# A change to a kernel

A Trainium2 kernel in raw Bass for eight cores. Each change is traced through the code before it is run; then its result is given, and at the end why.

## The inputs

From the reference program:

~~~python
kernel_name = 'mk_sandwich_d1_jaxref_1024_bdba94'
def setup_inputs(seed: int = 0):
    np.random.seed(seed)
    _w = jnp.asarray
    def _L0_attn_setup():
        import jax, jax.numpy as jnp
        import numpy as np
        B, S, H = (8, 2048, 1024)
        key = jax.random.key(seed)
        k1, k2, k3 = jax.random.split(key, 3)
        x = jax.random.normal(k1, (B, S, H), dtype=jnp.float32)
        W_qkv = jax.random.normal(k2, (3 * H, H), dtype=jnp.float32) / np.sqrt(H)
        W_out = jax.random.normal(k3, (H, H), dtype=jnp.float32) / np.sqrt(H)
        return {'x': x, 'W_qkv': W_qkv, 'W_out': W_out}
    _L0_attn_in = _L0_attn_setup()
    def _L0_ffn_setup():
        import jax, jax.numpy as jnp
        import numpy as np
        NUM_EXPERTS = 8
        TOP_K = 2
        key = jax.random.key(seed)
        ks = jax.random.split(key, 4)
        B, S, H, F = (4, 4096, 1024, 4096)
        x = jax.random.normal(ks[0], (B, S, H), dtype=jnp.float32)
        router_w = jax.random.normal(ks[1], (H, NUM_EXPERTS), dtype=jnp.float32) * 0.02
        w1 = jax.random.normal(ks[2], (H, F), dtype=jnp.float32) * 0.02
        b1 = jnp.zeros((F,), dtype=jnp.float32)
        w2 = jax.random.normal(ks[3], (F, H), dtype=jnp.float32) * 0.02
        b2 = jnp.zeros((H,), dtype=jnp.float32)
        return {'x': x, 'router_w': router_w, 'w1': w1, 'b1': b1, 'w2': w2, 'b2': b2}
    _L0_ffn_in = _L0_ffn_setup()
    _d = {
        "L0_attn_x": _L0_attn_in["x"],
        "L0_attn_W_qkv": _L0_attn_in["W_qkv"],
        "L0_attn_W_out": _L0_attn_in["W_out"],
        "L0_ffn_router_w": _L0_ffn_in["router_w"],
        "L0_ffn_w1": _L0_ffn_in["w1"],
        "L0_ffn_b1": _L0_ffn_in["b1"],
        "L0_ffn_w2": _L0_ffn_in["w2"],
        "L0_ffn_b2": _L0_ffn_in["b2"],
    }
    _x0 = _d["L0_attn_x"]
    _d["L0_attn_x"] = jax.random.normal(jax.random.fold_in(jax.random.key(seed), 1), (4, 4096, 1024), dtype=_x0.dtype)
    del _x0
    return _d
~~~

## The kernel

This version passes the check below. Parts that the changes do not touch are left out, as marked.

~~~python
import numpy as np
import ml_dtypes
import concourse.bass as bass
import concourse.mybir as mybir
from concourse.bass_utils import run_bass_kernel_spmd
F32 = mybir.dt.float32
BF16 = mybir.dt.bfloat16
AF = mybir.ActivationFunctionType
ALU = mybir.AluOpType
AX = mybir.AxisListType.X
H = 1024
HC = 8
TQ = 2048
NQT = 16
# ... lines 15 to 19 left out
KB = 1024
RT = 20
NJ = 16
NG = 8
NS = 8
# ... lines 25 to 40 left out
def js(g):
    return JO0 if g == 0 else list(range(NJ))
def fpos(g, fc):
    return g * NFC + fcs(g).index(fc)
def pair_items():
    items = [("s", 8 * g + s) for g in range(2) for s in range(NS)]
    for g in range(1, NG - 1):
# ... lines 48 to 51 left out
        items += [("s", n + s) for s in range(5, NS)]
# ... lines 53 to 56 left out
def build_program():
    nc = bass.Bass("TRN2", target_bir_lowering=False)
    def dram(name, shape, dt, kind="ExternalInput"):
        return nc.dram_tensor(name, shape, dt, kind=kind).ap()
    xo = dram("xo", [TQ, H], F32)
    xr = dram("xr", [TQ, H], F32)
    wq = dram("wq", [H, H], F32)
    wk = dram("wk", [2, 4, 128, H], F32)
    wv = dram("wv", [H, H], F32)
    wo = dram("wo", [H, H], F32)
    w1 = dram("w1", [H, FF], F32)
    w2 = dram("w2", [FF, H], F32)
    b1r = dram("b1r", [128, 32], F32)
    b2t = dram("b2t", [128, H], F32)
# ... lines 71 to 77 stand in the diff
    nc.alloc_sbuf_tensor("arena", [128, 212800], mybir.dt.uint8)
    base = nc.sbuf_base - 212800
    def at(name, cols, dt, off):
        return nc.alloc_sbuf_tensor_at(name, [128, cols], dt,
                                       offset=base + off)
    R1, R2 = 0, 64 * KB
    T1, T2, AM, BM = 128 * KB, 144 * KB, 160 * KB, 176 * KB
    ST, QT, SM = 192 * KB, 196 * KB, 204 * KB
    xnT = at("xnT", HC * TKV, BF16, R1)
    xn = at("xn", NKT * H, BF16, R2)
    wqb = at("wqb", HC * H, BF16, T1)
    wkb = at("wkb", HC * H, BF16, T2)
    wqf = at("wqf", HC * H, F32, R1)
    wkf = at("wkf", HC * H, F32, R1 + 32 * KB)
# ... lines 92 to 112 stand in the diff
    x2T = at("x2T", HC * 512, BF16, QT)
    hx = [at("hxa", 8 * 1792, BF16, R1 + 48 * KB),
          at("hxb", 8 * 1792, BF16, AM)]
    wr = [at(f"wr{n}", 8 * 512, BF16, R2 + 16 * KB + n * 8 * KB)
          for n in range(6)]
    wx = [at(f"wx{n}", 8 * 512, BF16, R1 + n * 8 * KB) for n in range(4)]
    x2r = [at("x2r0", H, F32, R1 + 76 * KB), at("x2r1", H, F32, AM + 28 * KB)]
    x2l = [at(f"x2l{p}", H, F32, R1 + 32 * KB + p * 4 * KB) for p in range(2)]
    yt = [at(f"yt{k}", H, F32, T1 + k * 4 * KB) for k in range(4)]
    b2b = at("b2b", H, F32, ST)
    small = [SM]
    def sm(name, cols, dt=F32):
        t = at(name, cols, dt, small[0])
        small[0] += (cols * (4 if dt is F32 else 2) + 31) // 32 * 32
# ... lines 127 to 131 left out
    dg = at("dg", 256, BF16, small[0])
# ... lines 133 to 167 left out
    pAll = nc.alloc_psum_tensor("pAll", [128, 4096], F32)
    bank = [pAll[:, b * 512:(b + 1) * 512] for b in range(8)]
    pair = [pAll[:, b * 1024:(b + 1) * 1024] for b in range(4)]
    tbank = [pAll[:, b * 512:(b + 1) * 512].bitcast(BF16) for b in range(8)]
    by4 = lambda a: a.rearrange("p (c q) -> p c q", c=4)
    held = []
    def sem(name):
        s = nc.alloc_semaphore(name)
        held.append(s)
        return s
    def sems(name, n):
        return [sem(f"{name}{i}") for i in range(n)]
    id_in, b_in, rw_in = (sem(n) for n in ("id_in", "b_in", "rw_in"))
    wq_in = sems("wq_in", HC)
# ... lines 182 to 188 stand in the diff
    w1_in = sems("w1_in", 8)
    w2_in = sems("w2_in", 6)
    wx_in = sems("wx_in", 2)
    x2T_in = sem("x2T_in")
    x2r_in = sems("x2r_in", 2)
    y_out = sems("y_out", 4)
    yl_out = sem("yl_out")
    am_mm, xt_mm, q_mm, b_mm = (sem(n) for n in ("am_mm", "xt_mm", "q_mm",
                                                 "b_mm"))
    s_mm, ctx_mm, o_mm = sem("s_mm"), sem("ctx_mm"), sem("o_mm")
    mt_mm, mb_mm, zz_mm, tx_mm = (sem(n) for n in ("mt_mm", "mb_mm", "zz_mm",
                                                   "tx_mm"))
    f1_mm, rt_mm, f2_mm = sem("f1_mm"), sem("rt_mm"), sem("f2_mm")
    ws_v, hs_v, ev_v, yl_v = (sem(n) for n in ("ws_v", "hs_v", "ev_v",
                                               "yl_v"))
    wq_a, wq_v, wk_v, wk1_a, wk1_v = (sem(n) for n in (
        "wq_a", "wq_v", "wk_v", "wk1_a", "wk1_v"))
    const_v = sem("const_v")
    am_a, am_v, bm_a, bm_v = (sem(n) for n in ("am_a", "am_v", "bm_a", "bm_v"))
    xst_v, xag_v, xnm_v, xln_v, xln_a = (sem(n) for n in (
        "xst_v", "xag_v", "xnm_v", "xln_v", "xln_a"))
    xrs_a, xT_a, xT_v, q_a, q_v = (sem(n) for n in (
        "xrs_a", "xT_a", "xT_v", "q_a", "q_v"))
    mx_v, sb_v, exp_a, md_v = (sem(n) for n in ("mx_v", "sb_v", "exp_a",
                                                "md_v"))
    fs_v, fe_a, pb_v, z_g, ez_a = (sem(n) for n in ("fs_v", "fe_a", "pb_v",
                                                    "z_g", "ez_a"))
    cx_a, cx_v, tc_a = sem("cx_a"), sem("cx_v"), sem("tc_a")
    l1st_v, l1ag_v, l1rs_a, l1nm_v = (sem(n) for n in (
        "l1st_v", "l1ag_v", "l1rs_a", "l1nm_v"))
    l2st_v, l2ag_v, l2rs_a, l2nm_v = (sem(n) for n in (
        "l2st_v", "l2ag_v", "l2rs_a", "l2nm_v"))
    l1ve_v, l1rs_g, l2ve_v, l2rs_g = (sem(n) for n in (
        "l1ve_v", "l1rs_g", "l2ve_v", "l2rs_g"))
    xm_a, x2_v, xnb_a = sem("xm_a"), sem("x2_v"), sem("xnb_a")
    h1_a, rl_v, re_g, rc_v, s2_v = (sem(n) for n in ("h1_a", "rl_v", "re_g",
                                                     "rc_v", "s2_v"))
    yst_v, yag_v, yve_v, yrs_g, ynm_v, ym_a, y_v = (
        sem(n) for n in ("yst_v", "yag_v", "yve_v", "yrs_g", "ynm_v", "ym_a",
# ... lines 228 to 238 left out
    def wait_w2(e, g, b, h):
        if g == 3 and b >= 5:
            e.wait_ge(wx_in[b - 5], 32)
        else:
            e.wait_ge(w2_in[(7 * g + b) % 3 * 2 + h],
# ... lines 244 to 256 stand in the diff
        if t >= 12:
            return pair[(0, 1, 3, 2)[t - 12]]
        return pair[ITEMS.index(("o", t)) % 2]
    def x2_bank(t):
        return (5, 4, 6, 7)[t - 12] if t >= 12 else 5 + t % 2
# ... lines 262 to 270 stand in the diff
        return {11: (16,), 12: (17,), 13: (18, 19), 14: (20, 21, 22),
                15: (23, 24, 25)}.get(k, (k + 5,) if 3 <= k <= 10 else ())
    def normed(e, t):
        if t % 2 == 0:
            e.wait_ge(xln_v, t // 2 + 1)
# ... lines 276 to 287 stand in the diff
        else:
            e.wait_ge(x2_out, 16 * t)
            e.wait_ge(xnb_a, t)
        e.dma_start(xf[:, :], xo[t * 128:(t + 1) * 128, :]
                    ).then_inc(xf_in, 16)
    def store_x2(e, t):
        e.wait_ge(x2_v, t + 1)
# ... lines 295 to 301 stand in the diff
        e.dma_start(x2T[:, p * 2048:(p + 1) * 2048].rearrange(
            "p (k f) -> p k f", k=2),
            xts[2 * p:2 * p + 2].rearrange("k p f -> p k f")
            ).then_inc(x2T_in, 16)
    def load_x2T(e, g):
        e.wait_ge(xt_out, 16 * (4 * g + 4))
        e.wait_ge(f1_mm, NFC * g)
        e.wait_ge(rt_mm, g)
        e.dma_start(x2T[:, :].rearrange("p (k f) -> p k f", k=4),
                    xts[4 * g:4 * g + 4].rearrange("k p f -> p k f")
                    ).then_inc(x2T_in, 16)
    def load_wq(e, c):
        e.dma_start(wqf[:, c * H:(c + 1) * H],
# ... lines 315 to 319 left out
    def prog_sync(e):
        for cp in range(4):
            load_wk(e, 0, cp)
            load_wq(e, 2 * cp)
            load_wq(e, 2 * cp + 1)
        for cp in range(4):
# ... lines 326 to 336 stand in the diff
            a = 2 * g - 2
            if g + 2 < NG:
                load_q(e, g + 2)
            if g == NG - 1:
# ... lines 341 to 354 left out
        e.wait_ge(ctx_mm, 8 * NG)
        e.wait_ge(z_g, 16 * NG)
# ... lines 357 to 359 left out
        for g in range(4):
            if g + 1 < 4:
                load_x2T(e, g + 1)
            for f in range(4 * g, 4 * g + 4):
                t = tile_of(f)
                if f == NQT - 1:
# ... lines 366 to 375 left out
    def load_w2g(e, j):
        if j == 0:
            e.wait_ge(b_mm, 16)
        else:
            e.wait_ge(ws_out, 16 * j)
        e.dma_start(ws[:, 0:2 * H].rearrange("p (r o) -> p r o", r=2),
                    w2[j * 256:(j + 1) * 256, :].rearrange(
                        "(r p) o -> p r o", p=128)).then_inc(w2g_in, 16)
    def store_ws(e, j):
        e.wait_ge(ws_v, j + 1)
        e.dma_start(w2s[:, :, j * 512:(j + 1) * 512].rearrange(
            "b p f -> p b f"),
            ws[:, :].rearrange("p (b f) -> p b f", b=7)).then_inc(ws_out, 16)
    def load_w1(e, n):
# ... lines 390 to 396 stand in the diff
            e.dma_start(w1h[n][:, :].rearrange("p (k f) -> p k f", k=8),
                        w1[:, n * 512:(n + 1) * 512].rearrange(
                            "(k p) f -> p k f", p=128)).then_inc(w1_in[n], 16)
            return
        m, k = n // 2, n % 2 * 4
        e.dma_start(w1b[m][:, k * 1024:(k + 4) * 1024].rearrange(
            "p (k f) -> p k f", k=4),
            w1[k * 128:(k + 4) * 128, m * 1024:(m + 1) * 1024].rearrange(
                "(k p) f -> p k f", p=128)).then_inc(w1_in[n], 16)
    def load_w2(e, g, b, h):
# ... lines 407 to 414 left out
        if n < 3:
            e.wait_ge(ctx_mm, 8 * NG)
# ... lines 417 to 430 left out
    def load_x2r(e, f):
# ... lines 432 to 440 left out
        if f % 4 == 0:
            e.wait_ge(x2_out, 16 * NQT)
            e.wait_ge(ctx_mm, 8 * NG)
# ... lines 444 to 449 left out
    def load_keys(e, t, src):
        row = (t % NQT) * 128
# ... lines 452 to 455 left out
    def add_z(e, g, s):
# ... lines 457 to 459 left out
        if s == 0:
            if g:
                e.wait_ge(z_g, 16 * g)
            e.tensor_tensor(zl[:, :], lo, hi, ALU.add).then_inc(z_g, 1)
            return
        e.wait_ge(z_g, n - 1)
        e.tensor_tensor(zl[:, :], zl[:, :], lo, ALU.add).then_inc(z_g, 1)
        e.wait_ge(z_g, n)
        e.tensor_tensor(zl[:, :], zl[:, :], hi, ALU.add).then_inc(z_g, 1)
    def fold_z(e, g):
        e.wait_ge(z_g, 16 * g + 15)
        if g:
# ... lines 472 to 477 stand in the diff
            load_keys(e, t, xo if t < NQT else xr)
        e.dma_start(rwb[:, :], rwr[:, :]).then_inc(rw_in, 16)
        e.wait_ge(am_mm, 16)
        for src, dst in ((wv, wvb), (wo, wob)):
            for c in range(0, HC, 2):
                e.dma_start(
                    dst[:, c * H:(c + 2) * H].rearrange("p (c o) -> p c o",
                                                        c=2),
# ... lines 486 to 504 stand in the diff
                        load_w1(e, 2)
                        load_w1(e, 3)
                    if s == 3:
                        rstd1_g(e, 12)
                        load_w1(e, 4)
                        load_w1(e, 5)
                    if s == 5:
# ... lines 512 to 524 stand in the diff
        for g in range(4):
            f = 4 * g
            e.wait_ge(rl_v, g + 1)
            e.tensor_tensor(rex[:, :], ebase[:, :], rl[:, :],
# ... lines 529 to 563 left out
    def cast_wk_a(e, cp):
        dst, src = wk_half(1, cp)
        e.wait_ge(wk_in[4 + cp], 16)
        e.copy(dst, src).then_inc(wk1_a, 1)
# ... lines 568 to 571 left out
    def cast_wq_a(e, c):
        cols = slice(c * H, c * H + 512)
        e.wait_ge(wq_in[c], 16)
        e.copy(wqb[:, cols], wqf[:, cols]).then_inc(wq_a, 1)
# ... lines 576 to 595 left out
    def copy_xT_v(e, t):
        e.wait_ge(xt_mm, t + 1)
        e.tensor_copy(xnT[:, :].rearrange("p (c t) -> p c t", t=TKV)[
            :, :, t * 128:(t + 1) * 128],
# ... lines 600 to 610 stand in the diff
        e.wait_ge(am_mm, 8 * half + i + 1)
        e.tensor_scalar(am[:, i * H + half * 512:i * H + (half + 1) * 512],
                        bank[i], 0.03125, None, ALU.mult).then_inc(am_v, 1)
    def copy_bm_v(e, n):
        hc = n // 2
        e.wait_ge(b_mm, n + 1)
        e.tensor_copy(bm[:, hc * H + 512:(hc + 1) * H],
                      bank[B_BANK[n]]).then_inc(bm_v, 1)
    def seg_max(e, g, s):
# ... lines 620 to 627 stand in the diff
        if s:
            e.wait_ge(mx_v, n)
            e.tensor_tensor(maxima(g, s), maxima(g, s), maxima(g, s - 1),
                            ALU.max).then_inc(mx_v, 1)
    def seg_sub(e, g, s):
        pr = ITEMS.index(("s", 8 * g + s)) % 2
        e.wait_ge(mx_v, 15 * g + 2 * s + 1)
        e.tensor_tensor(by4(pair[pr]), by4(pair[pr]),
                        maxima(g, s).unsqueeze(1).to_broadcast([128, 4, 256]),
                        ALU.subtract).then_inc(sb_v, 1)
    def segment(e, g, s):
        seg_max(e, g, s)
        seg_sub(e, g, s)
    def group_max(e, g):
        e.wait_ge(mt_mm, g + 1)
        e.tensor_reduce(mq[:, :], tbank[4][:, 0:256].rearrange(
            "p (t l) -> p t l", t=2), AX, ALU.max).then_inc(md_v, 1)
        e.wait_ge(md_v, 2 * g + 1)
        if g:
            e.wait_ge(mb_mm, g)
# ... lines 648 to 669 stand in the diff
        e.wait_ge(ctx_mm, 8 * g + 8)
        if g:
            e.wait_ge(o_mm, 2 * g)
        e.tensor_copy(cxT[:, 1024:2048], pair[3]).then_inc(cx_v, 1)
# ... lines 674 to 698 left out
    def norm1_add(e, i):
        p = i % 2
        e.wait_ge(xm_a, i + 1)
        e.scalar_tensor_tensor(xf[:, :], z_pair(i), rs1[:, p:p + 1], xf[:, :],
                               ALU.mult, ALU.add).then_inc(x2_v, 1)
# ... lines 704 to 725 left out
    def router_v(e, g):
# ... lines 727 to 729 left out
        wide = lambda a: a.unsqueeze(2).to_broadcast([128, 4, 8])
        lg, ex = v4(rl[:, :]), v4(rex[:, :])
        logits = v4(bank[b][:, 0:32])
# ... lines 733 to 767 left out
    def sum_w2_v(e, j):
        b = [ws[:, k * 512:(k + 1) * 512] for k in range(7)]
        e.wait_ge(w2g_in, 16 * (j + 1))
        e.tensor_tensor(b[4], b[0], b[3], ALU.add)
        e.tensor_tensor(b[5], b[2], b[3], ALU.add)
        e.tensor_tensor(b[6], b[0], b[1], ALU.add)
        e.tensor_tensor(b[1], b[1], b[3], ALU.subtract)
        e.tensor_tensor(b[2], b[2], b[0], ALU.subtract).then_inc(ws_v, 1)
    def sum_h_v(e, g, j):
        c = j % 8 * 1792
        s = lambda n, m=1: hx[j // 8][:, c + n * 256:c + (n + m) * 256]
        two = lambda a: a.rearrange("p (s t) -> p s t", s=2)
        e.wait_ge(h1_a, fpos(g, 2 * j + 1) + 1)
        e.tensor_tensor(two(s(4, 2)), two(s(0, 2)),
                        s(3).unsqueeze(1).to_broadcast([128, 2, 256]),
                        ALU.add)
        e.tensor_tensor(s(6), s(0), s(2), ALU.add).then_inc(hs_v, 1)
        e.wait_ge(hs_v, 2 * (g * NJ + js(g).index(j)) + 1)
        a11_a22 = hx[j // 8][:, c:c + 1024].rearrange(
            "p (s t) -> p s t", s=4)[:, 0:4:3]
        e.tensor_tensor(two(s(1, 2)), two(s(1, 2)), a11_a22,
                        ALU.subtract).then_inc(hs_v, 1)
    def gather_v(e, g, b, p):
        n = nth(g, b, p)
        z = bank[4 + n % 4]
        top, low = yt[p], yt[2 + p]
        lo, hi = slice(0, 512), slice(512, 1024)
        e.wait_ge(f2_mm, 2 * n + 2)
        if b == 0:
            if g == 0 and p == 0:
                e.wait_ge(b_in, 32)
                e.wait_ge(x2_out, 16 * NQT)
                e.wait_ge(xt_out, 16 * NQT)
            if g:
                e.wait_ge(y_out[2 + p], 16 * g)
            e.tensor_tensor(low[:, hi], z, b2b[:, hi],
                            ALU.add).then_inc(ev_v, 1)
        elif b == 1:
            e.tensor_tensor(low[:, lo], z, b2b[:, lo],
                            ALU.add).then_inc(ev_v, 1)
        elif b == 2:
# ... lines 809 to 814 left out
        elif b == 3:
# ... lines 816 to 819 left out
        elif b == 4:
# ... lines 821 to 824 left out
        elif b == 5:
# ... lines 826 to 832 left out
    def stats_y(e, g, b, p):
        k = (p, 2 + p)[b in (3, 6)]
        half = b in (2, 6)
        s = k * 12 + half * 6
# ... lines 837 to 843 stand in the diff
        e.wait_ge(yst_v, 8 * g + 4 + f % 4 + 1)
        e.bn_aggr(mvy[:, 2 * k:2 * k + 2],
                  sty[:, k * 12:k * 12 + 12]).then_inc(yag_v, 1)
        e.wait_ge(yag_v, f + 1)
        e.wait_ge(s2_v, g + 1)
# ... lines 849 to 854 stand in the diff
        e.wait_ge(ynm_v, 2 * f + 1)
        e.scalar_tensor_tensor(nmy[:, one], mvy[:, 2 * k:2 * k + 1], -1.0,
                               sr[:, one], ALU.mult,
                               ALU.mult).then_inc(ynm_v, 1)
    def finish_y(e, f):
        k = tile_of(f) % 4
        o = yt[k][:, :]
        e.wait_ge(ym_a, f + 1)
        e.scalar_tensor_tensor(o, o, sr[:, k:k + 1], residual(f)[:, :],
                               ALU.mult, ALU.add).then_inc(y_v, 1)
    def finish_last_v(e):
        f, k = NQT - 1, 3
# ... lines 867 to 878 left out
    def second_layer_v(e, g):
# ... lines 880 to 891 left out
        scale_y(e, f)
        gather_v(e, g, 6, 0)
        stats_y(e, g, 6, 0)
        scale_y(e, f + 1)
        finish_y(e, f)
# ... lines 897 to 900 left out
        scale_y(e, f + 2)
        finish_y(e, f + 1)
        gather_v(e, g, 6, 1)
        stats_y(e, g, 6, 1)
        if g < 3:
            scale_y(e, f + 3)
# ... lines 907 to 914 stand in the diff
        e.memset(eps[:, :], 1e-5).then_inc(const_v, 1)
        e.memset(mhalf[:, :], -0.5).then_inc(const_v, 1)
        e.memset(ebase[:, :], 2.718281828459045).then_inc(const_v, 1)
        for c in range(HC):
# ... lines 919 to 951 left out
        for s in range(6):
            segment(e, 0, s)
        copy_bm_v(e, 1)
        copy_bm_v(e, 3)
        segment(e, 0, 6)
        copy_bm_v(e, 5)
        segment(e, 0, 7)
        copy_bm_v(e, 7)
# ... lines 960 to 1033 stand in the diff
            norm1_shift(e, i)
            norm1_add(e, i)
            norm2_stats(e, i)
            norm2_shift(e, i)
        copy_ctx_v(e, g)
        for i in (14, 15):
            norm1_stats(e, i)
            norm1_shift(e, i)
            norm1_add(e, i)
# ... lines 1043 to 1066 left out
    def copy_xT(e, t):
        e.wait_ge(xt_mm, t + 1)
        e.copy(xnT[:, :].rearrange("p (c t) -> p c t", t=TKV)[
            :, :, t * 128:(t + 1) * 128],
            tbank[t if t < 4 else 4 + t % 4].rearrange(
# ... lines 1072 to 1081 stand in the diff
    def copy_am_a(e, half, i):
        e.wait_ge(am_mm, 8 * half + i + 1)
        e.mul(am[:, i * H + half * 512:i * H + (half + 1) * 512],
              bank[i], 0.03125).then_inc(am_a, 1)
    def copy_bm_a(e, n):
        hc = n // 2
        e.wait_ge(b_mm, n + 1)
        e.copy(bm[:, hc * H:hc * H + 512],
               bank[B_BANK[n]]).then_inc(bm_a, 1)
    def seg_exp(e, g, s):
# ... lines 1092 to 1102 stand in the diff
            m = n - 10
# ... lines 1104 to 1112 stand in the diff
        if g:
            e.wait_ge(o_mm, 2 * g)
        e.copy(cxT[:, 0:1024], pair[2]).then_inc(cx_a, 1)
    def square_z(e, g):
        q = g % 2 * 2
        e.wait_ge(zz_mm, g + 1)
        if g == NG - 1:
            e.wait_ge(l1ve_v, 2)
        e.activation(ez[:, q:q + 2], z_sums(g).rearrange(
            "p (t k) -> p t k", k=2)[:, :, 0], AF.Square,
# ... lines 1123 to 1131 stand in the diff
        r = rs1[:, p:p + 1]
        e.wait_ge(l1ag_v, i + 1)
        e.wait_ge(ez_a, i // 2 + 1)
        e.activation(r, mv1[:, 2 * p + 1:2 * p + 2], AF.Ln,
# ... lines 1136 to 1138 left out
    def norm1_a(e, i):
        p = i % 2
        e.wait_ge(l1nm_v, i + 1)
        e.wait_ge(xf_in, 16 * (i + 1))
# ... lines 1143 to 1149 left out
                     bias=eps[:, 0:1]).then_inc(l2rs_a, 1)
        e.wait_ge(l2rs_a, 2 * i + 1)
        e.activation(r, r, AF.Exp, scale=-0.5).then_inc(l2rs_a, 1)
    def norm2_a(e, i):
# ... lines 1154 to 1160 stand in the diff
    def gelu(e, g, fc):
        n = fpos(g, fc)
        b = (n + g + (n - g * NFC >= RT)) % 4
        e.wait_ge(f1_mm, n + 1)
        if n == 0:
            e.wait_ge(b_in, 16)
            e.wait_ge(s_mm, 8 * NG)
        if g == 0 and fc == 8:
            e.wait_ge(ctx_mm, 8 * NG)
        if g == 0 and fc == 16:
            e.wait_ge(o_mm, NQT)
            e.wait_ge(z_g, 16 * NG)
# ... lines 1173 to 1175 left out
        e.activation(hx[fc // 16][:, c:c + 512],
                     bank[b], AF.Gelu_apprx_tanh,
# ... lines 1178 to 1185 left out
    def finish_last_a(e):
        f, t, k = NQT - 1, NQT - 1, 3
# ... lines 1188 to 1194 left out
    def prog_scalar(e):
# ... lines 1196 to 1223 left out
        store_q(e, 3)
# ... lines 1225 to 1230 left out
        copy_bm_a(e, 2)
        seg_exp(e, 0, 6)
        copy_bm_a(e, 4)
        seg_exp(e, 0, 7)
# ... lines 1235 to 1259 stand in the diff
            seg_exp(e, g + 1, 2)
            norm2_rstd(e, a)
            norm2_a(e, a)
            seg_exp(e, g + 1, 3)
# ... lines 1264 to 1266 left out
            seg_exp(e, g + 1, 5)
            norm2_rstd(e, a + 1)
            norm2_a(e, a + 1)
            seg_exp(e, g + 1, 6)
# ... lines 1271 to 1281 stand in the diff
            norm1_a(e, i)
            norm2_a(e, i)
        copy_ctx_a(e, g)
        square_z(e, g)
# ... lines 1286 to 1295 stand in the diff
        norm1_a(e, 15)
        for n in range(13, 16):
            gelu(e, 0, FC0[n])
        norm2_a(e, 15)
        for n in range(16, 18):
            gelu(e, 0, FC0[n])
        copy_x2T(e, 14)
        for n in range(18, 20):
            gelu(e, 0, FC0[n])
        copy_x2T(e, 15)
# ... lines 1306 to 1319 left out
    def transpose_x(e, t):
# ... lines 1321 to 1324 left out
        elif t < 8:
            e.wait_ge((am_a, am_v)[t % 2], 8)
        elif t - 4 in BY_V:
# ... lines 1328 to 1330 left out
        for j in range(HC):
            ins = e.transpose(tbank[b][:, j * 128:(j + 1) * 128],
# ... lines 1333 to 1335 left out
    def project_q(e, g, j):
# ... lines 1337 to 1346 left out
        for i in range(HC):
            ins = e.matmul(
                bank[b], am[:, i * H + j * 128:i * H + (j + 1) * 128],
# ... lines 1350 to 1352 left out
    def form_b4(e):
        wait_keys(e, NKT - 1)
        for c in range(HC):
            if c % 2 == 0:
                e.wait_ge(vo_in[c // 2], 32)
            for n in range(4):
                hc, half = n // 2, n % 2
                ins = e.matmul(bank[B_BANK[n]],
# ... lines 1361 to 1366 left out
    def form_b(e, n):
# ... lines 1368 to 1370 left out
        for c in range(HC):
            ins = e.matmul(bank[B_BANK[n]],
# ... lines 1373 to 1381 left out
            e.wait_ge(q_v, 8)
            return
        was, m = ITEMS[r - 2]
        e.wait_ge(exp_a if was == "s" else x2_v, m + 1)
# ... lines 1386 to 1393 stand in the diff
        for c in range(4):
            k = (4 * s + c) * 128
# ... lines 1396 to 1402 stand in the diff
        e.wait_ge(mx_v, 15 * (g + 1))
        if g == 0:
            e.wait_ge(bm_v, 4)
        else:
            e.wait_ge(cx_a, g)
        for t in range(2):
            ins = e.transpose(tbank[4][:, t * 128:(t + 1) * 128],
                              maxima(g, NS - 1)[:, t * 128:(t + 1) * 128],
                              ident[:, :])
        ins.then_inc(mt_mm, 1)
    def share_max(e, g):
        e.wait_ge(md_v, 2 * g + 2)
        e.matmul(bank[4][:, 128:384], ones[:, :], dg[:, :], start=True,
                 stop=True).then_inc(mb_mm, 1)
    def sum_z(e, g):
        e.wait_ge(z_g, 16 * g + 16)
        if g == NG - 1:
            e.wait_ge(cx_a, NG)
        else:
            e.wait_ge(cx_v, g + 1)
        for t in range(2):
            ins = e.matmul(z_sums(g)[:, 2 * t:2 * t + 2],
                           zb[:, t * 128:(t + 1) * 128], ones[:, 0:2],
                           start=True, stop=True)
        ins.then_inc(zz_mm, 1)
# ... lines 1428 to 1439 stand in the diff
                e.wait_ge(tc_a, 2 * g - 2)
        for c in range(4):
            kb = 4 * s + c
            for h in range(HC):
                ins = e.matmul(
                    bank[4 + h // 2][:, h % 2 * 256:(h % 2 + 1) * 256],
# ... lines 1446 to 1450 left out
    def out_proj(e, t):
# ... lines 1452 to 1455 left out
        elif t < 14:
            e.wait_ge(h1_a, 2 * (t - 11))
        elif t == 15:
            e.wait_ge(ez_a, NG)
            e.wait_ge(tc_a, 14)
# ... lines 1461 to 1469 left out
    def transpose_x2(e, t):
# ... lines 1471 to 1473 left out
        elif t == 12:
            e.wait_ge(cx_a, NG)
        elif t == 13:
            e.wait_ge(ez_a, NG)
        else:
            e.wait_ge(x2_v, 15)
        for j in range(HC):
            ins = e.transpose(tbank[x2_bank(t)][:, j * 128:(j + 1) * 128],
                              xnb[t % 2][:, j * 128:(j + 1) * 128],
                              ident[:, :])
        ins.then_inc(tx_mm, 1)
    def ffn1(e, g, fc):
# ... lines 1486 to 1496 left out
        if n < 4:
            e.wait_ge(exp_a, 8 * NG - 1 + n // 2)
        elif n < 8:
# ... lines 1500 to 1502 left out
        for j in range(HC):
# ... lines 1504 to 1509 left out
            ins = e.matmul(bank[b].rearrange("p (k t) -> p k t", k=4), w,
# ... lines 1511 to 1520 left out
    def router(e, g):
# ... lines 1522 to 1525 left out
        for k in range(4):
            for j in range(HC):
                ins = e.matmul(
                    bank[n % 4][:, k * 8:(k + 1) * 8],
# ... lines 1530 to 1532 left out
    def ffn2(e, g, b, p):
        n = nth(g, b, p)
        if g == 0 and b == 0 and p == 0:
            e.wait_ge(tc_a, NQT)
            e.wait_ge(x2_v, NQT)
# ... lines 1538 to 1541 left out
        if b == 2 and p == 0:
            e.wait_ge(hs_v, 2 * NJ * (g + 1))
        mixed = g == 0 and b == 0 and p == 0
        for k, j in enumerate(js(0) if mixed else range(NJ)):
# ... lines 1546 to 1550 left out
            ins = e.matmul(bank[4 + n % 4], hx[j // 8][:, c:c + 128],
                           w2_half(g, b, j // 8)[:, j % 8 * 512:
                                                 (j % 8 + 1) * 512],
                           start=k == 0, stop=k == NJ - 1)
            if mixed and k == NJ - 1:
# ... lines 1556 to 1558 left out
    def prog_tensor(e):
        for c in range(HC):
            e.wait_ge(wk_v, c // 2 + 1)
            for i in range(HC):
# ... lines 1563 to 1566 left out
                ins = e.matmul(bank[i],
# ... lines 1568 to 1572 left out
        for c in range(4):
            e.wait_ge((wk1_v, wk1_a)[c // 2], 1)
            for i in range(HC):
                if c == 0:
                    e.wait_ge((am_a, am_v)[i % 2], i // 2 + 1)
                e.matmul(bank[i],
# ... lines 1579 to 1581 left out
        for i in range(HC):
            for c in range(4, HC):
                if i == 0 and c % 2 == 0:
                    e.wait_ge((wk1_v, wk1_a)[c // 2 - 2], 2)
                ins = e.matmul(bank[i],
# ... lines 1587 to 1604 left out
        for s in range(4):
            scores(e, 0, s)
# ... lines 1607 to 1609 left out
        scores(e, 0, 4)
        scores(e, 0, 5)
        form_b4(e)
        scores(e, 0, 6)
        form_b(e, 4)
        form_b(e, 5)
        scores(e, 0, 7)
        for n in range(6, 10):
            form_b(e, n)
        spread_max(e, 0)
        form_b(e, 10)
        form_b(e, 11)
# ... lines 1622 to 1639 stand in the diff
                context(e, g, s)
                if s == 3:
                    out_proj(e, a + 1)
                elif s < 3:
                    scores(e, g + 1, s + 2)
                elif s < 7:
                    scores(e, g + 1, s + 1)
        g = NG - 1
# ... lines 1648 to 1664 stand in the diff
        sum_z(e, g)
        out_proj(e, 14)
        ffn1(e, 0, FC0[6])
        ffn1(e, 0, FC0[7])
# ... lines 1669 to 1740 left out
~~~

## The check

Each version is built for the chip and then run in the instruction-level simulator with its race detector on. The run must end, and the outputs must be finite and agree with the reference within bounds. A version can fail by a data race, a semaphore race, a deadlock, NaN or inf, wrong values, a read of memory that it has not written, or a refusal by the build. The simulator fills memory that was never written with NaN and refuses most reads of bytes that still belong to an earlier tile. The race detector takes semaphore waits and drains, with what follows from them, as order. Queue order serves between TensorE's matmuls and transposes, except in the row-tile case below; on another engine it does not order a compute instruction's write after an earlier compute instruction's read, whatever the distance. It also counts as data races, when nothing orders them, two engines on one PSUM bank and 32-partition quadrant, reads included; two matmuls from different row tiles of one tiling mode into one bank and quadrant; and two Pool instructions in which different Q7 cores both read or both write the same 16 partitions, the cores being counted from each operand's start partition. A wait on an engine's compute instruction covers its earlier compute instructions. Most reads of SBUF or PSUM bytes last written under another tensor's name are refused, padding included.

## Change 1, to the kernel above

~~~diff
--- before.py
+++ after.py
@@ -71,7 +71,7 @@
     rwr = dram("rwr", [128, 64], F32)
     idb = dram("idb", [128, 128], BF16)
     y = dram("y", [TQ, H], F32, "ExternalOutput")
-    qs = dram("qs", [NG, 128, 2 * H], BF16, "Internal")
+    qs = dram("qs", [NG - 2, 128, 2 * H], BF16, "Internal")
     w2s = dram("w2s", [7, 128, NJ * 512], BF16, "Internal")
     x2s = dram("x2s", [NQT, 128, H], F32, "Internal")
     xts = dram("xts", [NQT, 128, H], BF16, "Internal")
@@ -92,21 +92,21 @@
     wvb = at("wvb", HC * H, BF16, T1)
     wob = at("wob", HC * H, BF16, T2)
     am = at("am", HC * H, BF16, AM)
-    qst = [at(f"qst{p}", 4 * H, BF16, BM + p * 8 * KB) for p in range(3)]
+    qst = [at(f"qst{g}", 4 * H, BF16, off) for g, off in enumerate(
+        (QT, BM + 8 * KB, BM, BM + 8 * KB))]
     bm = at("bm", HC * H, BF16, AM)
-    pT = [at(f"pT{n}", 1024, BF16, BM + (n + 6) % 10 * 2 * KB)
+    pT = [at(f"pT{n}", 1024, BF16, BM + n * 2 * KB)
           for n in range(10)]
-    pd = [at(f"pd{n}", 512, F32, BM + (n + 6) % 10 * 2 * KB)
-          for n in range(10)]
+    ps = [at(f"ps{n}", 512, F32, BM + n * 2 * KB) for n in range(10)]
     qt = [at(f"qt{p}", 2 * H, BF16, QT + p * 4 * KB) for p in range(2)]
     mxs = [at(f"mxs{p}", NS * 256, BF16, off)
-           for p, off in enumerate((T2 + 8 * KB, T1, BM + 8 * KB))]
+           for p, off in enumerate((T2 + 8 * KB, T1, ST))]
     cxT = at("cxT", 2 * H, BF16, T1 + 4 * KB)
     xf = at("xf", H, F32, T1 + 8 * KB)
     xnb = [at(f"xnb{p}", H, BF16, T1 + 12 * KB + p * 2 * KB) for p in range(2)]
     ws = at("ws", 7 * 512, BF16, T2)
     zl = at("zl", 512, F32, T2 + 12 * KB)
-    x2t = at("x2t", H, BF16, T2 + 14 * KB)
+    pd = at("pd", 512, F32, T2 + 14 * KB)
     w1h = [at(f"w1h{n}", HC * 512, BF16, T2 + n * 8 * KB) for n in range(2)]
     w1b = [None] + [at(f"w1b{n}", HC * 1024, BF16, R1 + (n - 1) * 16 * KB)
                     for n in range(1, 4)]
@@ -182,7 +182,7 @@
     wk_in = sems("wk_in", 8)
     x_in = sems("x_in", 16)
     vo_in = sems("vo_in", 4)
-    q_out = sems("q_out", 4)
+    q_out = sems("q_out", 3)
     q_in = sems("q_in", 2)
     xf_in, x2_out, xt_out = sem("xf_in"), sem("x2_out"), sem("xt_out")
     w2g_in, ws_out = sem("w2g_in"), sem("ws_out")
@@ -244,13 +244,17 @@
                       16 * ((7 * g + b) // 3 + 1))
     def slot(g, s):
         return pT[(8 * g + s) % 10]
-    def maxima(g, s):
+    def queries(g):
+        if g < 2:
+            return qst[0][:, g * 2048:(g + 1) * 2048]
+        return qt[g % 2]
+    def maxima(g, s, k=1):
         m = mxs[2 if g == 0 else g % 2]
-        return m[:, s * 256:(s + 1) * 256]
-    def differences(g, s):
+        return m[:, s * 256:(s + k) * 256]
+    def differences(g, f):
         if g == 0:
-            return bank[7][:, 0:256]
-        return pd[(8 * (g + 1) + 1) % 10][:, s % 2 * 256:(s % 2 + 1) * 256]
+            return bank[7]
+        return (pd, ps[(8 * (g + 1) + 1) % 10])[f % 2][:, :]
     def z_sums(g):
         return bank[7 if g < NG - 1 else 4][:, 384:388]
     def z_pair(t):
@@ -262,9 +266,9 @@
     def store_q(e, g):
         e.wait_ge(q_a, 6 * g + 6)
         e.wait_ge(q_v, 2 * g + 2)
-        e.dma_start(qs[2 * g:2 * g + 2].rearrange("k p f -> p k f"),
-                    qst[g % 3][:, :].rearrange("p (k f) -> p k f", k=2)
-                    ).then_inc(q_out[g], 16)
+        e.dma_start(qs[2 * g - 2:2 * g].rearrange("k p f -> p k f"),
+                    qst[g][:, :].rearrange("p (k f) -> p k f", k=2)
+                    ).then_inc(q_out[g - 1], 16)
     def x_slot(k):
         if k in (1, 2):
             return (2 * k + 2, 2 * k + 3)
@@ -276,12 +280,9 @@
         else:
             e.wait_ge(xln_a, t // 2 + 1)
     def load_q(e, g):
-        e.wait_ge(q_out[g // 2], 16)
-        if g == 0:
-            e.wait_ge(q_out[2], 16)
-        if g >= 2:
-            e.wait_ge(s_mm, 8 * (g - 1))
-        e.dma_start(qt[g % 2][:, :], qs[g]).then_inc(q_in[g % 2], 16)
+        e.wait_ge(q_out[g // 2 - 1], 16)
+        e.wait_ge(s_mm, 8 * (g - 1))
+        e.dma_start(qt[g % 2][:, :], qs[g - 2]).then_inc(q_in[g % 2], 16)
     def load_x(e, t):
         if t == 0:
             e.wait_ge(b_mm, 16)
@@ -295,7 +296,7 @@
         e.dma_start(x2s[t], xf[:, :]).then_inc(x2_out, 16)
     def store_xT(e, t):
         e.wait_ge(tc_a, t + 1)
-        e.dma_start(xts[t], x2t[:, :]).then_inc(xt_out, 16)
+        e.dma_start(xts[t], xnb[t % 2][:, :]).then_inc(xt_out, 16)
     def load_x2T0(e, p):
         e.wait_ge(xt_out, 16 * (2 * p + 2))
         e.wait_ge(s_mm, 8 * (NG - 1) + 8 * p)
@@ -326,11 +327,8 @@
             load_wk(e, 1, cp)
         e.dma_start(ident[:, :], idb[:, :]).then_inc(id_in, 16)
         e.dma_start(b1f[:, :], b1r[:, :]).then_inc(b_in, 16)
-        store_q(e, 0)
         store_q(e, 1)
-        load_q(e, 1)
         store_q(e, 2)
-        load_q(e, 0)
         load_x(e, 0)
         load_q(e, 2)
         for g in range(1, NG):
@@ -390,7 +388,7 @@
         if n == 0:
             e.wait_ge(ws_out, 16 * NJ)
         elif n == 1:
-            e.wait_ge(xt_out, 16 * NQT)
+            e.wait_ge(z_g, 16 * NG)
         else:
             e.wait_ge(s_mm, 8 * NG)
         if n < 2:
@@ -472,6 +470,14 @@
             e.wait_ge(zz_mm, g)
         e.tensor_tensor(zb[:, :], zl[:, 0:256], zl[:, 256:512],
                         ALU.add).then_inc(z_g, 1)
+    def stores_after(g, s):
+        if g == 0 and s == NS - 1:
+            return range(4)
+        if 1 <= g <= 6:
+            n = 4 + 2 * (g - 1) + (g > 1)
+            return {3: (n,), 5: (n + 1,) if g < 6 else (),
+                    7: (n + 2,) if g == 1 else ()}.get(s, ())
+        return ()
     def prog_gpsimd(e):
         e.wait_ge(wq_in[HC - 1], 16)
         for t in range(NKT):
@@ -486,19 +492,16 @@
                     src[c * 128:(c + 2) * 128, :].rearrange(
                         "(c p) o -> p c o", p=128)).then_inc(vo_in[c // 2], 16)
         load_w2g(e, 0)
-        j = 0
         for g in range(NG):
             for s in range(NS):
                 add_z(e, g, s)
                 if s == NS - 1:
                     fold_z(e, g)
-                if 1 <= g <= 5 and s in (1, 4, 7) or g == 6 and s == 1:
-                    store_ws(e, j)
-                    j += 1
-                if 1 <= j < NJ and s in (0, 2, 5) and g <= 6:
-                    if 3 * (g - 1) + (s + 2) // 3 == j:
-                        load_w2g(e, j)
-                if g == NG - 2 and s == 3:
+                for k in stores_after(g, s):
+                    store_ws(e, k)
+                    if k + 1 < NJ:
+                        load_w2g(e, k + 1)
+                if g == NG - 2 and s == 4:
                     load_w1(e, 0)
                 if g == NG - 1:
                     if s == 0:
@@ -512,13 +515,13 @@
                         rstd2_g(e, 12)
                         load_w1(e, 6)
                         load_w1(e, 7)
+        load_w1(e, 1)
         rstd1_g(e, 13)
         rstd2_g(e, 13)
         for n in range(4):
             e.wait_ge(f1_mm, 7 + 2 * n)
             load_w2(e, 0, n // 2, n % 2)
             (rstd1_g, rstd2_g)[n % 2](e, 14 + n // 2)
-        load_w1(e, 1)
         for n in range(4, 6):
             e.wait_ge(f1_mm, 14 + 2 * n)
             load_w2(e, 0, n // 2, n % 2)
@@ -600,11 +603,11 @@
             tbank[t if t < 4 else 4 + t % 4].rearrange("p (c t) -> p c t", c=HC)).then_inc(xT_v, 1)
     def copy_q_v(e, g, j):
         if g >= 3 and j == 1:
-            e.wait_ge(q_out[g - 3], 16)
+            e.wait_ge(q_out[0], 16)
         b = j % 4
         e.wait_ge(q_mm, g * HC + j + 1)
         e.tensor_copy(
-            qst[g % 3][:, :].rearrange("p (k j t) -> p k j t", k=2,
+            qst[g][:, :].rearrange("p (k j t) -> p k j t", k=2,
                                        j=HC)[:, :, j],
             bank[b].rearrange("p (k t) -> p k t", k=2)).then_inc(q_v, 1)
     def copy_am_v(e, half, i):
@@ -620,8 +623,6 @@
         n = 15 * g + 2 * s
         pr = ITEMS.index(("s", 8 * g + s)) % 2
         e.wait_ge(s_mm, 8 * g + s + 1)
-        if g == 0 and s == 0:
-            e.wait_ge(q_out[1], 16)
         e.tensor_reduce(maxima(g, s),
                         pair[pr].rearrange("p (c q) -> p q c", c=4), AX,
                         ALU.max).then_inc(mx_v, 1)
@@ -648,22 +649,24 @@
         e.tensor_scalar(dg[:, 0:128], ident[:, :], mq[:, 0:1], None, ALU.mult)
         e.tensor_scalar(dg[:, 128:256], ident[:, :], mq[:, 1:2], None,
                         ALU.mult).then_inc(md_v, 1)
-    def factor_sub(e, g, s):
-        n = 8 * g + s
+    def factor_sub(e, g, f):
+        two = lambda a: a.rearrange("p (s q) -> p s q", s=2)
         e.wait_ge(mb_mm, g + 1)
-        if g and s == 0:
+        if g and f == 1:
             e.wait_ge(z_g, 16 * g - 1)
-        if g == 0 and s:
-            e.wait_ge(fe_a, s)
-        elif s >= 2:
-            e.wait_ge(fe_a, n - 1)
-        e.tensor_tensor(differences(g, s), maxima(g, s), bank[4][:, 128:384],
+        if g == 0 and f:
+            e.wait_ge(fe_a, f)
+        elif f >= 2:
+            e.wait_ge(fe_a, 4 * g + f - 1)
+        e.tensor_tensor(two(differences(g, f)), two(maxima(g, 2 * f, 2)),
+                        bank[4][:, 128:384].unsqueeze(1).to_broadcast(
+                            [128, 2, 256]),
                         ALU.subtract).then_inc(fs_v, 1)
     def scale_p(e, g, s):
         n = 8 * g + s
         o = by4(slot(g, s))
         e.wait_ge(exp_a, n + 1)
-        e.wait_ge(fe_a, n + 1)
+        e.wait_ge(fe_a, n // 2 + 1)
         e.tensor_tensor(o, o, maxima(g, s).unsqueeze(1).to_broadcast(
             [128, 4, 256]), ALU.mult).then_inc(pb_v, 1)
     def copy_ctx_v(e, g):
@@ -837,7 +840,7 @@
         e.wait_ge(ev_v, nth(g, b, p) + 1)
         e.bn_stats(sty[:, s:s + 6], yt[k][:, half * 512:(half + 1) * 512]
                    ).then_inc(yst_v, 1)
-    def scale_y(e, f):
+    def scale_y(e, f, between=None):
         g, k = f // 4, tile_of(f) % 4
         q = g % 2 * 4 + k
         one = slice(k, k + 1)
@@ -849,6 +852,8 @@
         e.tensor_scalar(vey[:, one], mvy[:, 2 * k + 1:2 * k + 2],
                         s2[:, q:q + 1], 1e-5, ALU.mult,
                         ALU.add).then_inc(yve_v, 1)
+        if between is not None:
+            finish_y(e, between)
         e.wait_ge(yrs_g, f + 1)
         e.tensor_scalar(sr[:, one], rsy[:, one], sc[:, q:q + 1], None,
                         ALU.mult).then_inc(ynm_v, 1)
@@ -907,8 +912,7 @@
             finish_y(e, f + 2)
             finish_y(e, f + 3)
         else:
-            finish_y(e, f + 2)
-            scale_y(e, f + 3)
+            scale_y(e, f + 3, f + 2)
             finish_last_v(e)
     def prog_vector(e):
         e.memset(ones[:, :], 1.0).then_inc(const_v, 1)
@@ -960,74 +964,73 @@
         copy_bm_v(e, 9)
         group_max(e, 0)
         copy_bm_v(e, 11)
-        for s in range(4):
-            factor_sub(e, 0, s)
-        scale_p(e, 0, 0)
+        for f in range(3):
+            factor_sub(e, 0, f)
         copy_bm_v(e, 13)
-        for s in range(4, NS):
-            factor_sub(e, 0, s)
-        scale_p(e, 0, 1)
+        factor_sub(e, 0, 3)
+        for s in range(3):
+            scale_p(e, 0, s)
         copy_bm_v(e, 15)
-        for s in range(2, NS):
+        for s in range(3, NS):
             scale_p(e, 0, s)
+        j = 0
         for s in range(NS):
             segment(e, 1, s)
-        j = 0
+            if s % 2:
+                sum_w2_v(e, j)
+                j += 1
         for g in range(1, NG - 1):
             a = 2 * g - 2
             copy_ctx_v(e, g - 1)
             group_max(e, g)
             segment(e, g + 1, 0)
-            for s in range(4):
-                factor_sub(e, g, s)
+            factor_sub(e, g, 0)
+            factor_sub(e, g, 1)
             scale_p(e, g, 0)
-            for s in range(4, NS):
-                factor_sub(e, g, s)
+            factor_sub(e, g, 2)
+            factor_sub(e, g, 3)
             norm1_stats(e, a)
             seg_max(e, g + 1, 1)
             norm1_shift(e, a)
             seg_sub(e, g + 1, 1)
             norm1_add(e, a)
             scale_p(e, g, 1)
-            if j < NJ:
-                sum_w2_v(e, j)
-                j += 1
             segment(e, g + 1, 2)
             norm2_stats(e, a)
             scale_p(e, g, 2)
             norm2_shift(e, a)
             segment(e, g + 1, 3)
             scale_p(e, g, 3)
+            sum_w2_v(e, j)
+            j += 1
             segment(e, g + 1, 4)
             scale_p(e, g, 4)
             norm1_stats(e, a + 1)
             scale_p(e, g, 5)
             norm1_shift(e, a + 1)
-            if j < NJ:
+            segment(e, g + 1, 5)
+            norm1_add(e, a + 1)
+            if g < 6:
                 sum_w2_v(e, j)
                 j += 1
-            norm1_add(e, a + 1)
-            segment(e, g + 1, 5)
             norm2_stats(e, a + 1)
             scale_p(e, g, 6)
             norm2_shift(e, a + 1)
             segment(e, g + 1, 6)
             scale_p(e, g, 7)
-            if j < NJ:
+            if g == 1:
                 sum_w2_v(e, j)
                 j += 1
             segment(e, g + 1, 7)
         g = NG - 1
         copy_ctx_v(e, g - 1)
         group_max(e, g)
-        for s in range(4):
-            factor_sub(e, g, s)
+        factor_sub(e, g, 0)
+        factor_sub(e, g, 1)
         scale_p(e, g, 0)
-        for s in range(4, NS):
-            factor_sub(e, g, s)
-        for s in range(1, 5):
-            scale_p(e, g, s)
-        for s in range(5, NS):
+        factor_sub(e, g, 2)
+        factor_sub(e, g, 3)
+        for s in range(1, NS):
             scale_p(e, g, s)
         for i in (12, 13):
             norm1_stats(e, i)
@@ -1072,10 +1075,10 @@
                 "p (c t) -> p c t", c=HC)).then_inc(xT_a, 1)
     def copy_q_a(e, g, j):
         if g >= 3 and j == 0:
-            e.wait_ge(q_out[g - 3], 16)
+            e.wait_ge(q_out[0], 16)
         b = j % 4
         e.wait_ge(q_mm, g * HC + j + 1)
-        e.copy(qst[g % 3][:, :].rearrange("p (k j t) -> p k j t", k=2,
+        e.copy(qst[g][:, :].rearrange("p (k j t) -> p k j t", k=2,
                                           j=HC)[:, :, j],
                bank[b].rearrange("p (k t) -> p k t",
                                  k=2)).then_inc(q_a, 1)
@@ -1092,11 +1095,11 @@
         n = 8 * g + s
         pr = ITEMS.index(("s", n)) % 2
         e.wait_ge(sb_v, n + 1)
-        if n == 2:
-            e.wait_ge(q_out[2], 16)
+        if n == 0:
+            e.wait_ge(q_out[1], 16)
         if n == 4:
             e.wait_ge(q_out[0], 16)
-            e.wait_ge(q_out[3], 16)
+            e.wait_ge(q_out[2], 16)
         if n in (8, 9):
             e.wait_ge(pb_v, 8)
         if n >= 10:
@@ -1104,9 +1107,9 @@
             e.wait_ge(ctx_mm, m + 1)
             e.wait_ge(z_g, 16 * (m // 8) + 2 * (m % 8) + 1)
         e.activation(slot(g, s)[:, :], pair[pr], AF.Exp).then_inc(exp_a, 1)
-    def factor_exp(e, g, s):
-        e.wait_ge(fs_v, 8 * g + s + 1)
-        e.activation(maxima(g, s), differences(g, s),
+    def factor_exp(e, g, f):
+        e.wait_ge(fs_v, 4 * g + f + 1)
+        e.activation(maxima(g, 2 * f, 2), differences(g, f),
                      AF.Exp).then_inc(fe_a, 1)
     def copy_ctx_a(e, g):
         e.wait_ge(ctx_mm, 8 * g + 8)
@@ -1123,9 +1126,7 @@
             scale=1e-5 ** 0.5).then_inc(ez_a, 1)
     def copy_x2T(e, t):
         e.wait_ge(tx_mm, t + 1)
-        if t:
-            e.wait_ge(xt_out, 16 * t)
-        e.copy(x2t[:, :], tbank[x2_bank(t)]).then_inc(tc_a, 1)
+        e.copy(xnb[t % 2][:, :], tbank[x2_bank(t)]).then_inc(tc_a, 1)
     def norm1_rstd(e, i):
         p = i % 2
         q = i // 2 % 2 * 2 + p
@@ -1154,7 +1155,7 @@
         p = i % 2
         e.wait_ge(l2nm_v, i + 1)
         if i >= 2:
-            e.wait_ge(tx_mm, i - 1)
+            e.wait_ge(xt_out, 16 * (i - 1))
         e.activation(xnb[p][:, :], xf[:, :], AF.Identity,
                      bias=nm2[:, p:p + 1],
                      scale=rs2[:, p:p + 1]).then_inc(xnb_a, 1)
@@ -1235,25 +1236,24 @@
         copy_bm_a(e, 6)
         copy_bm_a(e, 8)
         copy_bm_a(e, 10)
-        for s in range(4):
-            factor_exp(e, 0, s)
+        factor_exp(e, 0, 0)
+        factor_exp(e, 0, 1)
         copy_bm_a(e, 12)
-        for s in range(4, NS):
-            factor_exp(e, 0, s)
+        factor_exp(e, 0, 2)
+        factor_exp(e, 0, 3)
         copy_bm_a(e, 14)
         for s in range(NS):
             seg_exp(e, 1, s)
         for g in range(1, NG - 1):
             a = 2 * g - 2
             copy_ctx_a(e, g - 1)
+            square_z(e, g - 1)
             if g >= 2:
                 copy_x2T(e, a - 2)
+                copy_x2T(e, a - 1)
             seg_exp(e, g + 1, 0)
-            square_z(e, g - 1)
-            for s in range(NS):
-                factor_exp(e, g, s)
-            if g >= 2:
-                copy_x2T(e, a - 1)
+            for f in range(4):
+                factor_exp(e, g, f)
             norm1_rstd(e, a)
             norm1_a(e, a)
             seg_exp(e, g + 1, 1)
@@ -1271,11 +1271,11 @@
             seg_exp(e, g + 1, 7)
         g = NG - 1
         copy_ctx_a(e, g - 1)
+        square_z(e, g - 1)
         copy_x2T(e, 10)
-        square_z(e, g - 1)
-        for s in range(NS):
-            factor_exp(e, g, s)
         copy_x2T(e, 11)
+        for f in range(4):
+            factor_exp(e, g, f)
         for n in range(4):
             gelu(e, 0, FC0[n])
         for i in (12, 13):
@@ -1286,10 +1286,10 @@
         for n in range(4, 8):
             gelu(e, 0, FC0[n])
         copy_x2T(e, 12)
+        copy_x2T(e, 13)
         norm1_a(e, 14)
         gelu(e, 0, FC0[8])
         gelu(e, 0, FC0[9])
-        copy_x2T(e, 13)
         norm2_a(e, 14)
         for n in range(10, 13):
             gelu(e, 0, FC0[n])
@@ -1386,8 +1386,8 @@
     def scores(e, g, s):
         n = 8 * g + s
         z = pair[ITEMS.index(("s", n)) % 2]
-        if s == 0:
-            e.wait_ge(q_in[g % 2], 16 * (g // 2 + 1))
+        if s == 0 and g >= 2:
+            e.wait_ge(q_in[g % 2], 16 * (g // 2))
         if g == 0:
             wait_keys(e, 4 * s + 3)
         wait_pair(e, "s", n)
@@ -1396,7 +1396,7 @@
             for j in range(HC):
                 ins = e.matmul(z[:, c * 256:(c + 1) * 256],
                                xnT[:, j * TKV + k:j * TKV + k + 128],
-                               qt[g % 2][:, j * 256:(j + 1) * 256],
+                               queries(g)[:, j * 256:(j + 1) * 256],
                                start=j == 0, stop=j == HC - 1)
         ins.then_inc(s_mm, 1)
     def spread_max(e, g):
@@ -1428,12 +1428,13 @@
     def context(e, g, s):
         e.wait_ge(pb_v, 8 * g + s + 1)
         if s == 0:
-            e.wait_ge(fe_a, 8 * g + 8)
+            e.wait_ge(fs_v, 4 * g + 4)
             if g:
                 e.wait_ge(cx_a, g)
                 e.wait_ge(cx_v, g)
                 e.wait_ge(ez_a, g)
             else:
+                e.wait_ge(fe_a, 4)
                 e.wait_ge(bm_a, 8)
                 e.wait_ge(bm_v, 8)
             if g >= 2:
@@ -1622,18 +1623,20 @@
         share_max(e, 0)
         for n in range(12, 16):
             form_b(e, n)
+        scores(e, 1, 0)
         for s in range(NS):
             context(e, 0, s)
-            scores(e, 1, s)
+            if s < NS - 1:
+                scores(e, 1, s + 1)
         for g in range(1, NG - 1):
             a = 2 * g - 2
             scores(e, g + 1, 0)
             spread_max(e, g)
+            sum_z(e, g - 1)
             if g >= 2:
                 transpose_x2(e, a - 2)
                 transpose_x2(e, a - 1)
             share_max(e, g)
-            sum_z(e, g - 1)
             out_proj(e, a)
             scores(e, g + 1, 1)
             for s in range(NS):
@@ -1648,17 +1651,17 @@
         ffn1(e, 0, FC0[0])
         ffn1(e, 0, FC0[1])
         spread_max(e, g)
+        sum_z(e, g - 1)
         transpose_x2(e, 10)
         transpose_x2(e, 11)
         share_max(e, g)
-        sum_z(e, g - 1)
         ffn1(e, 0, FC0[2])
         ffn1(e, 0, FC0[3])
         for s in range(NS):
             context(e, g, s)
             if s == 1:
                 out_proj(e, 12)
-            if s == 4:
+            if s == 3:
                 out_proj(e, 13)
         ffn1(e, 0, FC0[4])
         ffn1(e, 0, FC0[5])
~~~

### Trace

1. Hunks, in the diff's order.
- `qs` shrinks to NG-2 rows.
- `qst` becomes four names: QT, BM+8K, BM, BM+8K.
- `pT` loses its rotation. `ps` replaces the `pd` list, and one `pd` sits at T2+14K where `x2t` was.
- `mxs[2]` moves to ST. `q_out` has three members.
- `queries`, `maxima(k)`, `differences(f)` are new. `store_q`/`load_q` are re-indexed.
- `store_xT` reads `xnb[t % 2]`. `load_w1(1)` waits on `z_g` and moves earlier.
- `stores_after` reschedules the w2 sums. `seg_max` loses a wait.
- `factor_sub`/`factor_exp` take pairs. `scale_y` takes `between`.
- Vector, scalar and tensor orders move. `copy_x2T` writes `xnb` without its `xt_out` wait. `norm2_a` waits `xt_out`.

2. Queries: do groups 0 and 1 read finished bytes? The scores read `qst[0]`, the name the copies write. `wait_pair` shows `e.wait_ge(q_v, 8)`, all eight vector copies; the line before it is left out, so the matching `q_a` wait is not visible. `load_q(2)` writes `qt0` (QT..QT+4K) after `s_mm` 8, when group 0 has finished; `load_q(3)` waits 16. DRAM row g-2 matches `store_q(1)` writing rows 0 and 1. Scores g=2 wait `q_in[0]` 16, g=6 wait 48: loads 2, 4, 6 are three increments.

3. `qst3` overwrites `qst1`: both copy functions wait `q_out[0]`, store 1. Slots 0 to 3 lie on `qst2` (BM): n==0 waits `q_out[1]`. Slots 4 to 7 lie on `qst1`/`qst3`: n==4 waits `q_out[0]` and `q_out[2]`. Slots 8 and 9 lie on ST, now `mxs[2]`: `if n in (8, 9): e.wait_ge(pb_v, 8)`, which is past the last `scale_p(0,7)`.

4. Scratch for factors, g=1: f=0 writes `pd`, f=1 writes `ps[7]`. Slot 7 was last used by n=7. `z_g` 15 covers `add_z(0,7)`, and `copy_ctx_v(0)` waited `ctx_mm` 8. f=2 waits `fe_a` 5 and f=3 waits 6, the exps of f=0 and f=1. For g=7 it is `ps[5]`, last used by n=55, with `z_g` 111. `pd` from the previous group: `scale_p(g-1,7)` waited `fe_a` 4g.
Can `seg_exp(g+1,1)` overwrite `ps` before the scalar read ends? Queue order gives nothing there. It waits `seg_sub(g+1,1)`, which follows `norm1_shift(a)`, which needs `norm1_rstd(a)`, queued after the factor exps; the exact wait in `norm1_shift` is left out.

5. Group 0 differences fill bank 7, 512 fp32, one bank. `factor_sub(0,f)` waits `fe_a` f, so vector and scalar alternate. The operand `bank[4][:,128:384]` broadcast to [128,2,256] is the only PSUM input. `context` waits `fs_v` 4g+4 for bank 4 and, for group 0, `fe_a` 4 for bank 7. `B_BANK` is left out.

6. w2 sums: vector j runs 0..3 in group 1's segments, three at g=1 (4,5,6), two each for g=2..5 (7..14), one at g=6 (15). `stores_after` gives 0..3 at (0,7); 4,5,6; 7,8; 9,10; 11,12; 13,14; 15. Both total 16. Does gpsimd blocking at (0,7) on `ws_v` 4 starve anything? `seg_exp` n=17 needs `z_g` 15, already added. n=18 needs 17, after unblocking; `ws_v` 4 comes at `segment(1,7)`, before that. `load_w1(0)` at (6,4) follows store 15. No cycle.

7. `load_w1(1)` covers T2+8K..16K: `mxs0`, `zl`, `pd`. It waits `z_g` 128, which follows `pb_v` 64 and so `fe_a` 32.

8. `sum_z(g-1)` before the transposes: it waits `z_g` 16g and `cx_v` g. Scalar `square_z` now precedes `copy_x2T`, in the same order as the tensor queue. `context(g,0)` waits `ez_a` g before touching bank 7. PE `scores(1,0)` is item 8, waiting `exp_a` 7, long issued. `scale_y(f+3, f+2)`: scale f+2 is already complete, so `finish_y` waits on nothing later.

9. In-place transposed tile: `copy_x2T(t)` waits `tx_mm` t+1, so the transposes have read `xnb`; `store_xT(t)` waits `tc_a` t+1. `norm2_a(i)` rewrites `xnb[i%2]`, guarded by `xt_out` 16(i-1), meant as stores 0..i-2. Does that value mean store i-2 has landed?
The old `copy_x2T` had `if t: e.wait_ge(xt_out, 16 * t)`, so store t-1 finished before tile t could be stored: one store in flight. That wait is gone. For g=2, a=2: scalar runs `copy_x2T(0)`, `copy_x2T(1)` in a row, giving `tc_a` 1 and 2. `store_xT(0)` and `store_xT(1)` wait only `tc_a`, and both add 16 to `xt_out`. Then `norm2_a(2)` waits `xt_out` 16. With both stores in flight, 16 can be met by a mixture or by store 1 alone, while store 0 still reads `xnb[0]`.

10. Can something order the two? The Trainium skill's DMA page says completion is not FIFO per issuing engine, and that two DMAs in flight on one semaphore can satisfy an earlier threshold with the later one's increments. The code itself gives separate members of `q_out` to stores that overlap. The exact place of the calls in `prog_sync` (lines 341 to 354) is left out. A schedule that issues store a-1 only after `norm2_a(a)`, for instance behind `load_x(a+1)` with its `xnb_a` wait, would avoid the overlap; nothing printed shows it. Store a-2 must already come before `store_x2(a)`, since the old `copy_x2T(a-1)` waited on it ahead of `norm1_a(a)`.

11. A middle and last trip: g=4, a=6: `copy_x2T(4)`, `(5)`, then `norm2_a(6)` waits 80 with stores 4 and 5 able to be outstanding from 64. At the end `copy_x2T(12)`, `(13)` are adjacent and `norm2_a(14)` waits 208. The same ambiguity stands at every even i.

12. Weighing: layout, counts and factor pairing close on printed lines. The open fault is the shared `xt_out` after its serialising wait was removed, met first at `norm2_a(2)`: a wait which different increments can meet, with the `xnb[0]` overwrite as its consequence. It depends on the unseen placement of the stores. The forecast is a semaphore race.

Verdict before the run: it fails with a semaphore race (chance of passing: 36 in 100).

### Result

The version failed with a semaphore race.

~~~text
SemaphoreRace: Activation (I-3759) waits for semaphore $146 xt_out >= 16, which can be met by SP (I-219) (incremented it to 16) and also by SP (I-221) (incremented it to 32): on hardware the wait may pass after either.
~~~

## Trying a fix

Step 9 found this. Activation's `xt_out >= 16` is `norm2_a(2)`. SP's I-219 and I-221 are likely `store_xT(0)` and `store_xT(1)`. Since `copy_x2T` no longer serialises them, `store_xT` must; a wait there covers every tile and every reader of `xt_out`.

~~~diff
--- before.py
+++ after.py
@@ -297,4 +297,6 @@
     def store_xT(e, t):
         e.wait_ge(tc_a, t + 1)
+        if t:
+            e.wait_ge(xt_out, 16 * t)
         e.dma_start(xts[t], xnb[t % 2][:, :]).then_inc(xt_out, 16)
     def load_x2T0(e, p):
~~~

Store t is now issued only after stores 0 to t-1 have landed, so its increments follow those counted by any smaller `xt_out` threshold. The wait depends only on stores likely issued earlier by SP, so it should close no cycle. The counts stay at 16 per tile and no space changes. The remaining risk is another fault in the large reordering, especially among the left-out bank and slot waits. Chance of passing: 77 in 100.

The patched version passed the check.

The pass confirms that ordering the stores removes the reported race and closes no cycle; the patched version was not run on a chip. It cures the fault and gives up the overlap of two adjacent stores; SP's later DMAs also queue behind the wait. Restoring the wait in `copy_x2T` should serve too (not run), but would hold Activation. The place of the stores in SP's queue was inferred, as "likely" says.

## Why change 1 failed

For a wait for at least a count, an increment that it did not count is safe when ordered after the wait or after the increments that it counted. The message shows a store ordered after neither. The Trainium skill's DMA page gives the reason: early engine completions of a later DMA fill an earlier one's count. Before the change, `if t: e.wait_ge(xt_out, 16 * t)` in `copy_x2T` kept the stores apart. A chip could be harmed too: a store could send partly overwritten rows (not run).

The trace in hindsight. The forecast before the first run was right. Step 9 decided it, with the removed wait and two stores released by `tc_a` 1 and 2.

Step 9 goes too far, for a chip, in "or by store 1 alone, while store 0 still reads `xnb[0]`". Both stores are issued by SP and cover 128 partitions, so they use the same 16 DMA engines, and within one ring store 1's writes come after store 0's reads. Once store 1 has raised the count on all 16 engines, store 0 has read everything. The mixture, in which some engines have finished both stores while others still read for store 0, is what can release the wait too early, so its conclusion stands.

Step 10 left open where `prog_sync` issues the stores; the result settles that the overlap is possible. Steps 2, 4 and 5 rest partly on left-out lines, and the patched version leaves those parts alone.

To carry over. When a change removes a wait that kept DMAs on one shared semaphore one at a time, check every remaining wait on an intermediate count of it: with two in flight, that count no longer names a particular transfer.
